# Shortening the kernel's tail: where the fallback flag is loaded, and how the last two output parts get their third layer norm

A Trainium2 kernel in raw Bass, reviewed for correctness before it was run.

## The reference

~~~python
import numpy as np
import jax
import jax.numpy as jnp
def _softmax(x, axis=-1):
    return jax.nn.softmax(x, axis=axis)
def _gelu(x):
    return jax.nn.gelu(x, approximate=True)
def _silu(x):
    return jax.nn.silu(x)
def _sigmoid(x):
    return jax.nn.sigmoid(x)
def _layernorm(x, axis=-1, eps=1e-05):
    m = jnp.mean(x, axis=axis, keepdims=True)
    v = jnp.var(x, axis=axis, keepdims=True)
    return (x - m) / jnp.sqrt(v + eps)
def _scatter_add(tgt, idx, src, axis=0):
    return tgt.at[idx].add(src)
def _segment_sum(src, seg, n):
    return jax.ops.segment_sum(src, seg, n)
kernel_name = 'mk_sandwich_d1_jaxref_r4_3895c6'
def setup_inputs(seed: int=0):
    np.random.seed(seed)
    _w = jnp.asarray
    def _L0_attn_setup():
        import jax, jax.numpy as jnp
        import numpy as np
        import math
        B, S, D = (4, 512, 256)
        H = 16
        HD = D // H
        DL = 64
        LAMBDA_DECAY = 0.01
        key = jax.random.key(seed)
        ks = jax.random.split(key, 8)
        sc = lambda fan_in: 1.0 / math.sqrt(fan_in)
        return {'x': jax.random.normal(ks[0], (B, S, D), dtype=jnp.float32), 'W_q': jax.random.normal(ks[1], (D, D), dtype=jnp.float32) * sc(D), 'W_k': jax.random.normal(ks[2], (D, D), dtype=jnp.float32) * sc(D), 'W_v': jax.random.normal(ks[3], (D, D), dtype=jnp.float32) * sc(D), 'W_o': jax.random.normal(ks[4], (D, D), dtype=jnp.float32) * sc(D), 'W_down_kv': jax.random.normal(ks[5], (D, DL), dtype=jnp.float32) * sc(D), 'W_up_k': jax.random.normal(ks[6], (DL, D), dtype=jnp.float32) * sc(DL), 'W_up_v': jax.random.normal(ks[7], (DL, D), dtype=jnp.float32) * sc(DL)}
    _L0_attn_in = _L0_attn_setup()
    def _L0_ffn_setup():
        import jax, jax.numpy as jnp
        import numpy as np
        HIDDEN = 256
        N_ROUTED = 16
        N_SHARED = 2
        TOP_K = 2
        MID_R = HIDDEN // 4
        MID_S = HIDDEN // 2
        key = jax.random.key(seed)
        ks = jax.random.split(key, 8)
        s = 0.02
        return {'x': jax.random.normal(ks[0], (2, 256, HIDDEN), dtype=jnp.float32), 'router_w': jax.random.normal(ks[1], (HIDDEN, N_ROUTED), dtype=jnp.float32) * s, 'wg_r': jax.random.normal(ks[2], (N_ROUTED, HIDDEN, MID_R), dtype=jnp.float32) * s, 'wu_r': jax.random.normal(ks[3], (N_ROUTED, HIDDEN, MID_R), dtype=jnp.float32) * s, 'wd_r': jax.random.normal(ks[4], (N_ROUTED, MID_R, HIDDEN), dtype=jnp.float32) * s, 'wg_s': jax.random.normal(ks[5], (N_SHARED, HIDDEN, MID_S), dtype=jnp.float32) * s, 'wu_s': jax.random.normal(ks[6], (N_SHARED, HIDDEN, MID_S), dtype=jnp.float32) * s, 'wd_s': jax.random.normal(ks[7], (N_SHARED, MID_S, HIDDEN), dtype=jnp.float32) * s}
    _L0_ffn_in = _L0_ffn_setup()
    _d = {'L0_attn_x': _L0_attn_in['x'], 'L0_attn_W_q': _L0_attn_in['W_q'], 'L0_attn_W_k': _L0_attn_in['W_k'], 'L0_attn_W_v': _L0_attn_in['W_v'], 'L0_attn_W_o': _L0_attn_in['W_o'], 'L0_attn_W_down_kv': _L0_attn_in['W_down_kv'], 'L0_attn_W_up_k': _L0_attn_in['W_up_k'], 'L0_attn_W_up_v': _L0_attn_in['W_up_v'], 'L0_ffn_router_w': _L0_ffn_in['router_w'], 'L0_ffn_wg_r': _L0_ffn_in['wg_r'], 'L0_ffn_wu_r': _L0_ffn_in['wu_r'], 'L0_ffn_wd_r': _L0_ffn_in['wd_r'], 'L0_ffn_wg_s': _L0_ffn_in['wg_s'], 'L0_ffn_wu_s': _L0_ffn_in['wu_s'], 'L0_ffn_wd_s': _L0_ffn_in['wd_s']}
    _x0 = _d['L0_attn_x']
    _d['L0_attn_x'] = jax.random.normal(jax.random.fold_in(jax.random.key(seed), 1), (2, 2048, 256), dtype=_x0.dtype)
    del _x0
    return _d
def reference(L0_attn_x, L0_attn_W_q, L0_attn_W_k, L0_attn_W_v, L0_attn_W_o, L0_attn_W_down_kv, L0_attn_W_up_k, L0_attn_W_up_v, L0_ffn_router_w, L0_ffn_wg_r, L0_ffn_wu_r, L0_ffn_wd_r, L0_ffn_wg_s, L0_ffn_wu_s, L0_ffn_wd_s):
    def _L0_attn_ref(x, W_q, W_k, W_v, W_o, W_down_kv, W_up_k, W_up_v):
        import jax, jax.numpy as jnp
        import numpy as np
        import math
        B, S, D = (4, 512, 256)
        H = 16
        HD = D // H
        DL = 64
        LAMBDA_DECAY = 0.01
        b, s, d = x.shape
        q = x @ W_q
        k = x @ W_k
        v = x @ W_v
        latent_kv = (k + v) @ W_down_kv
        k_rec = (latent_kv @ W_up_k).reshape(b, s, H, HD).transpose(0, 2, 1, 3)
        v_rec = (latent_kv @ W_up_v).reshape(b, s, H, HD).transpose(0, 2, 1, 3)
        qh = q.reshape(b, s, H, HD).transpose(0, 2, 1, 3)
        scores = jnp.einsum('bhqd,bhkd->bhqk', qh, k_rec) / math.sqrt(d)
        t = jnp.arange(s, dtype=jnp.float32)
        decay = jnp.exp(-LAMBDA_DECAY * jnp.abs(t[:, None] - t[None, :]))
        scores = scores * decay[None, None, :, :]
        attn = jax.nn.softmax(scores, axis=-1)
        out = jnp.einsum('bhqk,bhkd->bhqd', attn, v_rec)
        out = out.transpose(0, 2, 1, 3).reshape(b, s, d)
        return out @ W_o
    def _L0_ffn_ref(x, router_w, wg_r, wu_r, wd_r, wg_s, wu_s, wd_s):
        import jax, jax.numpy as jnp
        import numpy as np
        HIDDEN = 256
        N_ROUTED = 16
        N_SHARED = 2
        TOP_K = 2
        MID_R = HIDDEN // 4
        MID_S = HIDDEN // 2
        orig_shape = x.shape
        flat = x.reshape(-1, orig_shape[-1])
        gs = jnp.einsum('td,ndm->tnm', flat, wg_s)
        us = jnp.einsum('td,ndm->tnm', flat, wu_s)
        out = jnp.einsum('tnm,nmd->td', jax.nn.silu(gs) * us, wd_s)
        logits = (flat @ router_w).astype(jnp.float32)
        probs = jax.nn.softmax(logits, axis=-1)
        weights, indices = jax.lax.top_k(probs, TOP_K)
        weights = weights / (weights.sum(axis=-1, keepdims=True) + 1e-09)
        weights = weights.astype(x.dtype)
        comb = jnp.sum(jax.nn.one_hot(indices, N_ROUTED, dtype=x.dtype) * weights[..., None], axis=1)
        g = jnp.einsum('td,edm->tem', flat, wg_r)
        u = jnp.einsum('td,edm->tem', flat, wu_r)
        h = jax.nn.silu(g) * u
        h = h * comb[:, :, None]
        out = out + jnp.einsum('tem,emd->td', h, wd_r)
        return out.reshape(orig_shape)
    x = L0_attn_x
    x = x + _layernorm(_L0_attn_ref(_layernorm(x, axis=-1), L0_attn_W_q, L0_attn_W_k, L0_attn_W_v, L0_attn_W_o, L0_attn_W_down_kv, L0_attn_W_up_k, L0_attn_W_up_v), axis=-1)
    x = x + _layernorm(_L0_ffn_ref(_layernorm(x, axis=-1), L0_ffn_router_w, L0_ffn_wg_r, L0_ffn_wu_r, L0_ffn_wd_r, L0_ffn_wg_s, L0_ffn_wu_s, L0_ffn_wd_s), axis=-1)
    return x
_drawn_inputs = setup_inputs
def setup_inputs(seed=0):
    import zlib
    import numpy as np
    out = dict(_drawn_inputs(seed))
    spreads = {}
    factors = {}
    for name, (base, spread) in spreads.items():
        noise = np.random.default_rng([zlib.crc32(name.encode()), seed]).standard_normal(out[name].shape)
        drawn = base * np.exp(spread * noise) if base else spread * noise
        out[name] = jnp.asarray(drawn.astype(out[name].dtype))
    for name, factor in factors.items():
        out[name] = (out[name] * factor).astype(out[name].dtype)
    return out
~~~

## The kernel before

This version passed the check below.

Parts that the change does not touch are left out, as marked.

~~~python
import numpy as np
import concourse.bass as bass
from concourse import mybir
from contextlib import ExitStack
F32 = mybir.dt.float32
U32 = mybir.dt.uint32
I32 = mybir.dt.int32
BF16 = mybir.dt.bfloat16
F32R = mybir.dt.float32r
ALU = mybir.AluOpType
ACT = mybir.ActivationFunctionType
AX = mybir.AxisListType
P = 128
B, S, D = 2, 2048, 256
T = B * S
H, HD = 16, 16
LAT = 64
DECAY = 0.01
KD = D // P
STRIP = 32
KT = S // P
CH = 512
QC = S // CH
CT = CH // P
NB = T // CH
NE, MR = 16, 64
NSH, MS = 2, 128
HT = (NSH * MS + NE * MR) // P
EPT = P // MR
LN_EPS = 1e-5
TOP_EPS = 1e-9
SAFE = 60.0
STACK_ROWS = 6 * HD
STACK_DMAS = 12
TILE_ROWS = 4 * HD
HALVES_DMAS = 16
BF16_ONES = float(np.array([0x3F803F80], np.uint32).view(np.float32)[0])
PRIME = 2
NT = 48
ROWS_X = NE * S
FLAGS = 936
def aligned(at):
    return (at + 31) // 32 * 32
def emit(nc, io):
    ctx = ExitStack()
    with ctx:
        sb = lambda n, s, d=F32: ctx.enter_context(nc.sbuf_tensor(n, s, d))
        given = []
        def sem(n):
            given.append(nc.alloc_semaphore(n))
            return given[-1]
        ident = sb("ident", [P, P])
        small = sb("small", [P, 2096])
        xT = sb("xT", [P, KD, T])
        V_all = sb("V_all", [P, B * H, KT, HD])
        decay = sb("decay", [P, 2, S])
        w_qk = sb("w_qk", [P, 2, KD, D])
        w_unit = sb("w_unit", [P, 2, KD, P])
        stack_at = aligned(nc.sbuf_base)
        stack = sb("stack", [P, 2, 4, S], BF16)
        part = sb("part", [P, 2, 2, 3, CH], BF16)
        work_at = aligned(nc.sbuf_base)
        work = sb("work", [P, 17408])
        K_st = nc.alloc_sbuf_tensor_at("K_st", [P, 2, 2, S], F32R, offset=stack_at)
        Q_st = nc.alloc_sbuf_tensor_at("Q_st", [P, 2, 2, S // 2], F32R, offset=work_at + 4 * 3 * S)
        ps = ctx.enter_context(nc.psum_tensor("ps", [P, 8, CH], F32))
        dram = lambda n, s: nc.dram_tensor(n, s, F32, kind="Internal").ap()
        attn_dram = dram("attn_dram", [T, D])
        halves_dram = nc.dram_tensor("halves_dram", [4, B * H, HD, 2, S], F32, kind="Internal").ap()
        xs_dram = [dram(f"xs_dram{b}", [ROWS_X, D]) for b in range(B)]
        y_dram = [dram(f"y_dram{b}", [NT * P, D]) for b in range(B)]
        parts_dram = nc.dram_tensor("parts_dram", [4, 3, B * H, HD, S], BF16, kind="Internal").ap()
        common = dict(nc=nc, io=io, sem=sem, ident=ident, xT=xT, V_all=V_all, decay=decay, small=small,
                      w_qk=w_qk, w_unit=w_unit, stack=stack, part=part, work=work, ps=ps,
                      attn_dram=attn_dram, parts_dram=parts_dram, xs_dram=xs_dram, y_dram=y_dram, halves_dram=halves_dram, K_st=K_st, Q_st=Q_st)
        late_keys = prologue(**common)
        layer(**common, attend=attention, late_keys=late_keys)
        flags = small[:, FLAGS:FLAGS + B * H // 2 + 1].bitcast(I32)
        beyond = nc.values_load(flags[0:1, 0:1], min_val=0, max_val=1)
        with nc.If(beyond == 1):
            nc.all_engine_barrier()
            nc.clear_and_free_semaphores(given)
            nc.all_engine_barrier()
            common["sem"] = lambda n: nc.alloc_semaphore("s_" + n)
            prologue_shifted(**common)
            layer(**common, attend=attention_shifted)
def carve(t, at, *shape):
    n = int(np.prod(shape))
    v = t[:, at:at + n]
    names = "abcd"[:len(shape)]
    if len(shape) > 1:
        v = v.rearrange(f"p ({' '.join(names)}) -> p {' '.join(names)}", **{k: s for k, s in zip(names[1:], shape[1:])})
    return v
def diagonal_masks(small):
    return carve(small, 1840, P), carve(small, 1968, P)
def chunk_at(c):
    return slice(c * CH, (c + 1) * CH) if isinstance(c, int) else bass.ds(c * CH, CH)
def store_parts(sp, parts_dram, part, rows, cols, which, done):
    for a in range(2):
        dst = parts_dram[2 * which + a].rearrange("i h d s -> i (h d) s")[:, rows, cols]
        sp.dma_start(dst.rearrange("i r s -> r i s"), part[:, which, a]).then_inc(done, 16)
def load_stack(sp, stack, parts_dram, m, par, done):
    for kind in range(4):
        src = parts_dram[kind].rearrange("i h d s -> i (h d) s")[:, bass.ds(m * HD, HD)]
        for pt, row, count in ((0, 0, 3), (1, 3, 2), (2, 5, 1)):
            parts = src[pt:pt + 1].to_broadcast([count, HD, S]) if kind < 2 else src[0:count]
            sp.dma_start(stack[row * HD:(row + count) * HD, par, kind, :], parts).then_inc(done, 16)
def store_halves(sp, halves_dram, part, rows, c, which, done):
    at = (c % 2) * (S // 2) + (c // 2) * CH if which == 0 else c * CH
    cols = slice(at, at + CH) if isinstance(at, int) else bass.ds(at, CH)
    for a in range(2):
        dst = halves_dram[2 * which + a].rearrange("h d i s -> (h d) i s")[rows, :, cols]
# ... lines 113 to 138 left out
def prologue(nc, io, sem, ident, xT, V_all, decay, small, w_qk, w_unit, K_st, Q_st, work, ps, halves_dram, **_):
# ... lines 140 to 175 left out
    with nc.Block() as block:
# ... lines 177 to 211 left out
        def _(pool):
            nc.gpsimd.memset(mhalf, -0.5).then_inc(half_set, 1)
            pool.wait_ge(half_set, 1)
            def low_parts(k):
# ... lines 216 to 218 left out
            for n in range(NB):
                pool.wait_ge(var_eps, n + 1)
                nc.gpsimd.tensor_tensor(rs[:, n], ve[:, n], mhalf, ALU.pow).then_inc(shift_c, 1)
                pool.wait_ge(shift_c, n + 1)
                nc.gpsimd.tensor_tensor(shift[:, n], neg_mean[:, n], rs[:, n], ALU.mult).then_inc(rstd, 1)
                if n == 1:
                    pool.wait_ge(eff_sb, 1)
# ... lines 226 to 236 left out
        def _(dve):
# ... lines 238 to 257 left out
            for n in range(NB):
                dve.wait_ge(x_in[n % 4], 16 * (n // 4 + 1))
                for j in range(CT):
                    i = nc.vector.bn_stats(bn[:, n, j], xin[n % 4][:, j])
                i.then_inc(stats, 1)
                dve.wait_ge(stats, n + 1)
                for j in range(CT):
                    i = nc.vector.bn_aggr(mv[:, n, j], bn[:, n, j])
                i.then_inc(aggr, 1)
                dve.wait_ge(aggr, n + 1)
                nc.vector.tensor_scalar(neg_mean[:, n], mv[:, n, :, 0], -1.0, None, ALU.mult)
                nc.vector.tensor_scalar(ve[:, n], mv[:, n, :, 1], LN_EPS, None, ALU.add).then_inc(var_eps, 1)
                if n == 1:
                    dve.wait_ge(eff_ps, 1)
# ... lines 272 to 331 left out
        def _(act):
# ... lines 333 to 336 left out
            def normalise(n):
                act.wait_ge(rstd, n + 1)
                if n >= 2:
                    act.wait_ge(xT_ps, 2 * (n - 1))
# ... lines 341 to 367 left out
def attention(nc, sem, ident, xT, V_all, decay, small, w_qk, w_unit, K_st, Q_st, work, ps, attn_dram, halves_dram, first_block, late_keys, **_):
# ... lines 369 to 381 left out
    FALL, RISE = 0, 1
    ACC = 6
# ... lines 384 to 389 left out
    NSTEP = KT
    HALF = S // 2
    NHALF = 2 * NSTEP
    NPAIR = B * H // 2
    PPU = P // HD // 2
    SCALE = 1.0 / D ** 0.5
    PREPS = 2 * (NPAIR - PPU)
# ... lines 397 to 429 left out
    with nc.Block() as block:
        @block.sync
        def _(sp):
            def store_att(it):
                wait(sp, "att_sb", 2 * it + 2)
                dst = attn_dram.rearrange("(b t p) (u d) -> b u p t d", b=B, p=P, d=2 * HD)
                sp.dma_start(dst[bass.ds(it // (H // 2), 1), bass.ds(it % (H // 2), 1)].rearrange("b u p t d -> p (b u t) d"), att).then_inc(s_["att_out"], 16)
            def pair(it, prep, first, last):
                for par in range(2):
                    n = it * 2 + par
# ... lines 440 to 469 left out
        def _(pool):
# ... lines 471 to 476 left out
            values(0, 0)
            def pair(it, prep, first, last):
                for par in range(2):
                    n = it * 2 + par
# ... lines 481 to 494 left out
        def _(dve):
# ... lines 496 to 530 left out
            def set_flag():
                dve.wait_ge(bd_all, 1)
                nc.vector.tensor_tensor(bound_new[:, 0:1], bound_all[:, 0:1], bound_all[:, 1:2], ALU.mult).then_inc(bd_link, 1)
                dve.wait_ge(bd_link, 1)
                nc.vector.tensor_scalar(flags[:, 0:1], bound_new[:, 0:1], SAFE, None, ALU.is_gt).then_inc(flag, 1)
            def pair(it, prep, first, last):
                for par in range(2):
                    n = it * 2 + par
# ... lines 539 to 563 left out
        def _(pe):
# ... lines 565 to 586 left out
            def transposes(m, par):
# ... lines 588 to 590 left out
                i.then_inc(s_["oT_ps"], 1)
            def pair(it, prep, first, last):
                for par in range(2):
                    n = it * 2 + par
# ... lines 595 to 599 left out
                    for s in range(NSTEP):
                        if first and par == 0 and s and s % CT == 0:
                            pe.wait_ge(late_keys[s // CT], 16 * 8)
                        scores(par, n, s, 0)
                        if s >= 2:
# ... lines 605 to 635 left out
        def _(act):
            first_block["scalar_start"](act)
            prime(act, "exp_done")
            def pair(it, prep, first, last):
                for par in range(2):
                    n = it * 2 + par
# ... lines 642 to 664 left out
def prologue_shifted(nc, io, sem, ident, xT, V_all, decay, small, w_qk, w_unit, stack, part, work, ps, parts_dram, **_):
# ... lines 666 to 698 left out
    with nc.Block() as block:
# ... lines 700 to 730 left out
        def _(pool):
            nc.gpsimd.memset(mhalf, -0.5).then_inc(half_set, 1)
            pool.wait_ge(half_set, 1)
            for n in range(NB):
                pool.wait_ge(var_eps, n + 1)
                nc.gpsimd.tensor_tensor(rs[:, n], ve[:, n], mhalf, ALU.pow).then_inc(shift_c, 1)
                pool.wait_ge(shift_c, n + 1)
                nc.gpsimd.tensor_tensor(shift[:, n], neg_mean[:, n], rs[:, n], ALU.mult).then_inc(rstd, 1)
                if n == 1:
                    pool.wait_ge(eff_sb, 1)
                    nc.gpsimd.tensor_copy(w_unit[:, :, :, :], w_qk[:, :, :, 0:P]).then_inc(w_set, 1)
                if n >= NB - 4:
                    if n == NB - 4:
                        pool.wait_ge(w_set, 1)
                    pool.wait_ge(rstd, n + 1)
                    par, kind, value = ((0, 0, 0.0), (0, 2, BF16_ONES), (1, 0, 0.0), (1, 2, BF16_ONES))[n - (NB - 4)]
                    rows = stack[STACK_ROWS:P, par, kind:kind + 2, :].rearrange("p a s -> p (a s)").bitcast(F32)
# ... lines 748 to 750 left out
        def _(dve):
# ... lines 752 to 777 left out
            for n in range(NB):
                dve.wait_ge(x_in[n % 4], 16 * (n // 4 + 1))
                for j in range(CT):
                    i = nc.vector.bn_stats(bn[:, n, j], xin[:, n % 4, j])
                i.then_inc(stats, 1)
                dve.wait_ge(stats, n + 1)
                for j in range(CT):
                    i = nc.vector.bn_aggr(mv[:, n, j], bn[:, n, j])
                i.then_inc(aggr, 1)
                dve.wait_ge(aggr, n + 1)
                nc.vector.tensor_scalar(neg_mean[:, n], mv[:, n, :, 0], -1.0, None, ALU.mult)
                nc.vector.tensor_scalar(ve[:, n], mv[:, n, :, 1], LN_EPS, None, ALU.add).then_inc(var_eps, 1)
                if n == 1:
                    dve.wait_ge(eff_ps, 1)
# ... lines 792 to 851 left out
        def _(act):
# ... lines 853 to 856 left out
            def normalise(n):
                act.wait_ge(rstd, n + 1)
                if n >= 2:
                    act.wait_ge(xT_ps, 2 * (n - 1))
# ... lines 861 to 876 left out
def attention_shifted(nc, sem, ident, xT, V_all, decay, small, w_qk, w_unit, stack, part, work, ps, attn_dram, parts_dram, first_block, **_):
# ... lines 878 to 896 left out
    QL, QU, KL, KU = range(4)
    ACC = 6
# ... lines 899 to 905 left out
    NSTEP = KT
    HALF = S // 2
    NHALF = 2 * NSTEP
    NPAIR = B * H // 2
    PPU = P // HD // 2
    ROWS = 6 * HD
    SCALE = 1.0 / D ** 0.5
# ... lines 913 to 949 left out
    with nc.Block() as block:
        @block.sync
        def _(sp):
# ... lines 953 to 962 left out
            guarded(sp, 0, lambda: shift_rows(0, 0), {"mx_rows": 6 * 16})
            def pair(it, prep, first, last):
                for par in range(2):
                    n = it * 2 + par
# ... lines 967 to 995 left out
        def _(pool):
# ... lines 997 to 1020 left out
            pool.wait_ge(vg_set, 3)
            def pair(it, prep, first, last):
                for par in range(2):
                    n = it * 2 + par
# ... lines 1025 to 1038 left out
        def _(dve):
# ... lines 1040 to 1059 left out
            def set_flag(slot):
# ... lines 1061 to 1063 left out
                at = flags[:, slot:slot + 1] if isinstance(slot, int) else flags[:, bass.ds(slot, 1)]
                nc.vector.tensor_scalar(at, bound_new[:, 0:1], SAFE, None, ALU.is_gt).then_inc(s_["flag"], 1)
            def normalise(m, par):
                wait(dve, "pv_done", (m + 1) * NSTEP)
# ... lines 1068 to 1085 left out
            def maxima(m, par, bank):
# ... lines 1087 to 1096 left out
                wait(dve, "mx_all", m + 1)
                nc.vector.tensor_scalar(mneg[:, 0:KT], mneg[:, 0:KT], -1.0, None, ALU.mult).then_inc(s_["mx_neg"], 1)
                wait(dve, "mxT_ps", m + 1)
                if not isinstance(m, int) or m:
# ... lines 1101 to 1120 left out
            guarded(dve, 0, lambda: maxima(0, 0, ACC + 1), counts)
            def pair(it, prep, first, last):
                for par in range(2):
                    n = it * 2 + par
# ... lines 1125 to 1142 left out
        def _(pe):
# ... lines 1144 to 1202 left out
            guarded(pe, 0, lambda: maxima(0, 0, ACC + 1), counts)
            def pair(it, prep, first, last):
                for par in range(2):
                    n = it * 2 + par
# ... lines 1207 to 1252 left out
        def _(act):
            first_block["scalar_start"](act)
            prime(act, "exp_done", "dexp")
            def pair(it, prep, first, last):
                for par in range(2):
                    n = it * 2 + par
# ... lines 1259 to 1280 left out
def layer(nc, io, sem, ident, xT, V_all, decay, small, w_qk, w_unit, stack, part, work, ps, attn_dram, xs_dram, y_dram, attend, **rest):
    SG, SU, DOWN, GU, TR, R = 0, 1, (2, 3), (4, 7), 5, 6
# ... lines 1283 to 1328 left out
    AFTER_ATT = 1088
# ... lines 1330 to 1355 left out
    out_done = [sem(f"out_done{i}") for i in range(2)]
    def need(eng, s, v):
        if v > 0:
            eng.wait_ge(s, v)
# ... lines 1360 to 1365 left out
    PARTS = [(n, 0, CT) for n in range(NB - 1)] + [(NB - 1, 0, CT // 2), (NB - 1, CT // 2, CT // 2)]
    tiles_of_part = lambda q: [PARTS[q][0] * CT + PARTS[q][1] + j for j in range(PARTS[q][2])]
    NP = NT // 2
    ORDER = [("T1", 1), ("LA", 2), ("EX", 0), ("KX", 0), ("Y", 1), ("TP", 0, 0), ("TP", 0, 1), ("RK", 0), ("U", 0, 0), ("PL", 0), ("CA", 0),
             ("S1", 1), ("SC", 0, 0), ("U", 0, 1), ("N1", 1, 0), ("N1", 1, 1), ("LX", 2), ("H", 0, 0), ("S2", 1), ("H", 0, 1), ("N2", 1), ("SC", 0, 1)]
    for r in (1, 2):
        ORDER += [("T1", r + 1), ("LA", r + 2), ("D", r - 1, 0), ("Y", r + 1), ("Z", r - 1, 0), ("T2", r), ("D", r - 1, 1), ("SC", r - 1, 2), ("S1", r + 1),
                  ("SC", r - 1, 3), ("LG", r), ("Z", r - 1, 1), ("N1", r + 1, 0), ("N1", r + 1, 1), ("LX", r + 2), ("U", r, 0), ("EX", r), ("U", r, 1), ("S2", r + 1),
                  ("TP", r, 0), ("TP", r, 1), ("H", r, 0), ("RK", r), ("H", r, 1), ("N2", r + 1), ("PL", r), ("CA", r), ("SC", r, 0), ("SC", r, 1)]
    ORDER += [("D", 2, 0), ("SC", 2, 2), ("T2", 3), ("Z", 2, 0), ("T1", 4), ("LA", 5), ("LG", 3), ("Y", 4), ("EX", 3), ("D", 2, 1), ("S1", 4), ("SC", 2, 3), ("Z", 2, 1),
              ("TP", 3, 0), ("TP", 3, 1), ("N1", 4, 0), ("U", 3, 0), ("RK", 3), ("N1", 4, 1), ("LX", 5), ("PL", 3), ("S2", 4), ("SC", 3, 0), ("N2", 4)]
    ORDER += [("T1", 5), ("LA", 6), ("TB", 0, 0), ("TB", 0, 1), ("T2", 4), ("SC", 3, 1), ("H", 3, 0), ("Y", 5), ("LG", 4), ("SC", 3, 2), ("S1", 5), ("SC", 3, 3), ("U", 3, 1),
              ("TB", 0, 2), ("TB", 0, 3), ("EX", 4), ("N1", 5, 0), ("N1", 5, 1), ("LX", 6), ("H", 3, 1), ("FE", 0), ("TP", 4, 0), ("D", 3, 0), ("Z", 3, 0), ("D", 3, 1),
              ("S2", 5), ("TP", 4, 1), ("Z", 3, 1), ("RK", 4), ("N2", 5), ("PL", 4), ("CA", 4), ("SC", 4, 0), ("SC", 4, 1)]
    for r, i in ((5, -1), (6, 5)):
        ORDER += [("T1", r + 1), ("LA", r + 2), ("P", 0, i), ("T2", r), ("FR", 0, 2 * r - 10), ("P", 0, i + 1), ("LG", r), ("Y", r + 1), ("EX", r), ("FR", 0, 2 * r - 9),
                  ("P", 0, i + 2), ("SC", r - 1, 2), ("S1", r + 1), ("SC", r - 1, 3), ("P", 0, i + 3), ("TP", r, 0), ("N1", r + 1, 0), ("P", 0, i + 4),
                  ("N1", r + 1, 1), ("LX", r + 2), ("TP", r, 1), ("RK", r), ("S2", r + 1), ("P", 0, i + 5), ("PL", r), ("CA", r), ("N2", r + 1), ("SC", r, 0), ("SC", r, 1)]
    ORDER += [("SC", 6, 2), ("SC", 6, 3), ("P", 0, 11), ("T2", 7), ("P", 0, 12), ("LG", 7), ("EX", 7), ("P", 0, 13), ("TP", 7, 0), ("P", 0, 14), ("TP", 7, 1), ("RK", 7), ("P", 0, 15), ("PL", 7)]
    ORDER += [("SC", 7, j) for j in range(CT)]
    ORDER += [("P", 0, 16), ("TB", 1, 0), ("P", 0, 17), ("TB", 1, 1), ("P", 0, 18), ("TB", 1, 2), ("P", 0, 19), ("TB", 1, 3), ("P", 0, 20), ("FR", 1, 0), ("P", 0, 21),
              ("FR", 1, 1), ("P", 0, 22), ("FR", 1, 2), ("P", 0, 23), ("FE", 1), ("FR", 1, 3), ("U", 4, 0), ("P", 0, 24), ("H", 4, 0), ("P", 0, 25), ("U", 4, 1)]
    behind = {i: [] for i in range(-1, NP + 12)}
    behind[-1] += [("H", 4, 1)]
    behind[0] += [("D", 4, 0), ("Z", 4, 0)]
    behind[1] += [("D", 4, 1), ("Z", 4, 1)]
    for n, i in enumerate((7, 12, 17, 22)):
        for j in range(CT):
            behind[5 * n + j - 1].append(("GA", n, j))
        for k in range(4):
            behind[i + k].append(("SM", n, k))
        behind[i + 4] += [("ST", n, 0)]
        behind[i + 5] += [("ST", n, 1), ("F3", n)]
        behind[i + 7].append(("N3", n, 0))
        behind[i + 8].append(("N3", n, 1))
        behind[i + 9].append(("AD", n))
    for i in range(-1, NP + 2):
        ORDER += [("P", 1, i)] + behind[i]
    gathers = lambda n: [("GA", n, j) for j in range(CT)]
    sums = lambda q: [("SM", q, k) for k in range(4)]
    stats = lambda q: [("ST", q, 0), ("ST", q, 1)]
    norm = lambda q: [("N3", q, 0), ("N3", q, 1)]
    last = behind[NP + 2] + behind[NP + 3]
    ORDER += gathers(4) + [("U", 5, 0)] + last + [("H", 5, 0), ("U", 5, 1)] + gathers(5) + norm(3) + [("H", 5, 1), ("U", 6, 0), ("AD", 3), ("D", 5, 0), ("D", 5, 1), ("Z", 5, 0), ("Z", 5, 1), ("U", 6, 1)]
    ORDER += sums(4) + [("H", 6, 0)] + stats(4) + [("F3", 4)] + gathers(6) + [("U", 7, 0), ("H", 6, 1), ("D", 6, 0)] + norm(4) + [("D", 6, 1), ("Z", 6, 0), ("Z", 6, 1), ("U", 7, 1)]
    ORDER += sums(5) + [("H", 7, 0), ("AD", 4)] + stats(5) + [("F3", 5)] + gathers(7) + [("H", 7, 1), ("D", 7, 0), ("D", 7, 1)] + norm(5) + [("Z", 7, 0), ("Z", 7, 1)]
    ORDER += sums(6) + [("AD", 5)] + stats(6) + [("F3", 6)] + norm(6)
    ORDER += sums(7) + stats(7) + [("F3", 7), ("AD", 6)] + norm(7) + sums(8) + stats(8) + [("F3", 8), ("AD", 7)] + norm(8) + [("AD", 8)]
    uses = {"T1": (T1, T1 + 1), "Y": (Y, Y + 1), "T2": (T2, T2 + 1), "LG": (LG,), "RK": (RK,)}
    sequence = [(0, u) for u in range(RK)]
    for what, n, *_ in ORDER:
        sequence += [(n, u) for u in uses.get(what, ())]
    turn = {ru: i for i, ru in enumerate(sequence)}
    PAIRED = turn[(6, T1)]
    def up_banks(r, h):
        if h == 0 or r == 4:
            return SG, SU
        return (GU[0], DOWN[0]) if r < 4 else GU
    def down_banks(r):
        return (SG, SU) if r <= 4 else (TR, R) if r == 6 else DOWN
    def copies(i):
        return sum(u < LG for _, u in sequence[:i])
    def copied(eng, r, use):
        eng.wait_ge(r_cp, copies(turn[(r, use)] + 1))
    def taken(eng, i):
        need(eng, r_cp, copies(i))
        need(eng, r_dv, i - copies(i))
    def bank_of(i):
        if i < RK:
            return R
        return (R, TR if i < PAIRED else SG)[i % 2]
    def load_attention(sp, m):
        need(sp, r_ps, turn[(m - 1, T1 + 1)] + 1 if m else 0)
        if m == 4:
            sp.wait_ge(*att_stored)
        sp.dma_start(at_in, a_dram[:, m]).then_inc(a_in, 16)
    def load_x(sp, m):
        need(sp, x1_sb, m)
        sp.dma_start(x_in, x_dram[:, m]).then_inc(xr_in, 16)
    def router(pe, r, use):
# ... lines 1446 to 1507 left out
    def second_norm(act, r):
# ... lines 1509 to 1514 left out
        for j in range(CT):
            i_ = nc.scalar.activation(xn[r % 2][:, j], x1_of(r)[:, j], ACT.Identity, bias=shift2[:, j:j + 1], scale=rstd[1][:, j:j + 1])
        i_.then_inc(xn_sb, 1)
    def keep_x1(act, r):
        act.wait_ge(xn_sb, 1)
# ... lines 1520 to 1523 left out
    def first_factors(pool, r):
        pool.wait_ge(ve1, r + 1)
        nc.gpsimd.tensor_tensor(rstd[0], var[0], mhalf, ALU.pow).then_inc(rs1, 1)
    def second_factors(pool, r):
        pool.wait_ge(ve2, r + 1)
        need(pool, xn_sb, r)
        nc.gpsimd.tensor_tensor(rstd[1], var[1], mhalf, ALU.pow).then_inc(rs2, 1)
        pool.wait_ge(rs2, r + 1)
        nc.gpsimd.tensor_tensor(shift2, neg_mean, rstd[1], ALU.mult).then_inc(sh2, 1)
    linked = [0]
    def link(dve, ins):
# ... lines 1535 to 1545 left out
    def first_statistics(dve, r):
        copied(dve, r, Y + 1)
        statistics(dve, 0, lambda j: y[:, j])
        nc.vector.tensor_tensor(var[0], var[0], mv[0][:, :, 1], ALU.add).then_inc(ve1, 1)
    def first_norm(dve, r):
        dve.wait_ge(rs1, r + 1)
        for j in range(CT):
            i_ = nc.vector.tensor_scalar(y[:, j], y[:, j], mv[0][:, j, 0:1], rstd[0][:, j:j + 1], ALU.subtract, ALU.mult)
        i_.then_inc(yn_sb, 1)
    def first_sum(dve, r):
        dve.wait_ge(yn_sb, r + 1)
        dve.wait_ge(xr_in, r * 16 + 16)
        nc.vector.tensor_tensor(x1_of(r), y, x_in, ALU.add).then_inc(x1_sb, 1)
    def second_statistics(dve, r):
# ... lines 1560 to 1562 left out
        nc.vector.tensor_scalar(neg_mean, mv[1][:, :, 0], -1.0, None, ALU.mult)
        nc.vector.tensor_tensor(var[1], var[1], mv[1][:, :, 1], ALU.add).then_inc(ve2, 1)
    def bc(v, w):
        return v.unsqueeze(2).to_broadcast([P, CT, w])
# ... lines 1567 to 1574 left out
    def top_picks(dve, r):
# ... lines 1576 to 1581 left out
        for j in range(CT):
            i_ = nc.vector.max_index(idx[:, j], top[:, j], ex[:, j])
        i_.then_inc(idx_sb, 1)
    def top_weights(dve, r):
        dve.wait_ge(idx_sb, r + 1)
# ... lines 1587 to 1682 left out
    CONSTANTS = 8 * 16
# ... lines 1684 to 1696 left out
    def gpsimd_start(pool):
        nc.gpsimd.memset(mhalf, -0.5).then_inc(pool_set, 1)
        pool.wait_ge(pool_set, 1)
    def gpsimd_first(pool, s):
# ... lines 1701 to 1738 left out
    IN_TABLE = "experts are sums of NE - 1 comparisons, rows are bounded by their expert's last tile"
    def pair_no(b, i):
        return b * NP + i
    PAIRS = B * NP
    with nc.Block() as block:
        @block.sync
        def _(sp):
# ... lines 1746 to 1771 left out
            def store(q):
                n, first, count = PARTS[q]
                sp.wait_ge(res_sb, q + 1)
                sp.dma_start(out_dram[:, n, first:first + count], res[q % 2][:, 0:count]).then_inc(out_done[q % 2], 16)
            for what, n, *at in ORDER:
                if what == "LA" and n < NB:
# ... lines 1778 to 1783 left out
                elif what == "P":
                    if at[0] >= 0:
                        fetch(n, at[0] + 3)
                    keep(n, at[0] - 2)
                elif what == "AD":
                    store(n)
            for par in range(2):
                sp.wait_ge(out_done[par], 16 * len(PARTS[par::2]))
        @block.gpsimd
        def _(pool):
            def few_calls(done, t, i):
                if t >= 0:
                    n = t // CT
                    pool.wait_ge(done[n % 2][i], 16 * (CT * (n // 2) + t % CT + 1))
            def scatter(r, j):
                if j == 0:
                    pool.wait_ge(zero_in, 16 * B)
                    pool.wait_ge(put_sb, r + 1)
                    pool.wait_ge(xn_sb, r + 1)
                for i in range(2):
                    few_calls(put_done, r * CT + j - 1, i)
                    at = put_at[:, r * CT + j, i:i + 1]
                    nc.gpsimd.indirect_dma_start(xs_dram[r // 4], bass.IndirectOffsetOnAxis(ap=at, axis=0), xn[r % 2][:, j], None).then_inc(put_done[r % 2][i], 16)
            def fetched(n, j, i):
                return yg_last[i] if n == PARTS[-1][0] and j >= PARTS[-1][1] else yg_in[n % 2][i]
            def gather(n, j):
                b = n // 4
                if n % 4 == 0 and j == 0:
                    pool.wait_ge(get_sb, b + 1)
                    for par in range(2):
                        pool.wait_ge(y_out[par], 16 * NP // 2 * (b + 1))
                if j == 0:
                    need(pool, sum_sb, 2 * (n - 1))
                for i in range(2):
                    if n < 4:
                        few_calls(yg_in, n * CT + j - 1, i)
                    at = get_at[:, n * CT + j, i:i + 1]
                    nc.gpsimd.indirect_dma_start(yg[n % 2][:, j, i], None, y_dram[b], bass.IndirectOffsetOnAxis(ap=at, axis=0)).then_inc(fetched(n, j, i), 16)
            def third_factors(q):
                _, _, count = PARTS[q]
                pool.wait_ge(ve3, q + 1)
                need(pool, zn_sb, q)
                nc.gpsimd.tensor_tensor(rstd[2][:, 0:count], var[2][:, 0:count], mhalf[:, 0:count], ALU.pow).then_inc(rs3, 1)
                pool.wait_ge(rs3, q + 1)
                nc.gpsimd.tensor_tensor(shift3[:, 0:count], neg_mean3[:, 0:count], rstd[2][:, 0:count], ALU.mult).then_inc(sh3, 1)
            for what, n, *at in ORDER:
                if what == "S1":
                    first_factors(pool, n)
                elif what == "S2":
                    second_factors(pool, n)
                elif what == "SC":
                    scatter(n, at[0])
                elif what == "GA":
                    gather(n, at[0])
                elif what == "F3":
                    third_factors(n)
        @block.scalar
        def _(act):
            experts = {}
            def silu(r, h):
                if r == 0 and h == 0:
                    act.wait_ge(*att_stored)
                act.wait_ge(sg_ps, 2 * r + h + 1)
                need(act, hid_sb, 2 * (r - 1) + h + 1 if r else 0)
                nc.scalar.activation(gate_s[h], ps[:, up_banks(r, h)[0]], ACT.Silu).then_inc(silu_sb, 1)
            def keep_sums(r, half):
                act.wait_ge(sd_ps, 2 * r + half + 1)
                dst = zs[:, r * CT + 2 * half:r * CT + 2 * half + 2]
                nc.scalar.copy(dst, ps[:, down_banks(r)[half]].rearrange("p (j d) -> p j d", j=2)).then_inc(zs_sb, 1)
            def slot(b, i):
                if 0 <= i < NP:
                    g = pair_no(b, i)
                    act.wait_ge(gu_ps, g + 1)
                    need(act, hr_sb, g - 1)
                    gates = ps[:, GU[g % 2], 0:2 * P].rearrange("p (a i m) -> p a i m", a=2, i=2)[:, :, 0]
                    nc.scalar.activation(gate_r[:, g % 2], gates, ACT.Silu).then_inc(gate_sb, 1)
# ... lines 1860 to 1862 left out
                    if i % 2 == 0:
                        _, values = nc.values_load_multi_w_load_instructions(exp_tab[0:1, b, 2 * i:2 * i + 4], engines=[mybir.EngineType.Activation], min_val=0,
                                                                             max_val=(NE - 1) * 2 * MR, skip_runtime_bounds_check_because=IN_TABLE)
                        experts[i], experts[i + 1] = values[1], values[3]
                    need(act, dn_ps, g - 1)
                    nc.scalar.copy(w_b[MR:P, g % 2], w_dr[MR:P, bass.ds(experts[i] * 2, D)]).then_inc(wb_sb, 1)
                if 0 <= i - 2 < NP:
# ... lines 1870 to 1873 left out
            def third_norm(q, half):
                tiles = tiles_of_part(q)
                if half == 0:
                    act.wait_ge(sh3, q + 1)
                for j in range(half * len(tiles) // 2, (half + 1) * len(tiles) // 2):
                    t = tiles[j]
                    i_ = nc.scalar.activation(zs[:, t], zs[:, t], ACT.Identity, bias=shift3[:, j:j + 1], scale=rstd[2][:, j:j + 1])
                if half:
                    i_.then_inc(zn_sb, 1)
            for what, n, *at in ORDER:
                if what in ("T1", "Y", "T2"):
# ... lines 1885 to 2003 left out
        def _(dve):
            def hidden(r, h):
                dve.wait_ge(su_ps, 2 * r + h + 1)
                dve.wait_ge(silu_sb, 2 * r + h + 1)
                need(dve, sd_ps, 2 * r)
                nc.vector.tensor_tensor(hid_s[:, h], gate_s[h], ps[:, up_banks(r, h)[1]], ALU.mult).then_inc(hid_sb, 1)
            def slot(b, i):
                if 0 <= i + 1 < NP:
                    g = pair_no(b, i + 1)
                    dve.wait_ge(tr_ps, g + 1)
                    need(dve, gu_ps, g - 1)
                    nc.vector.tensor_copy(xsT[:, g % 2].rearrange("p k a t -> p (k a t)"), ps[:, TR]).then_inc(tr_sb, 1)
                if 0 <= i - 1 < NP:
                    g = pair_no(b, i - 1)
                    dve.wait_ge(hT_ps, g + 1)
                    need(dve, dn_ps, g - 1)
                    nc.vector.tensor_copy(hT[:, g % 2], ps[:, GU[g % 2], 2 * P:3 * P]).then_inc(hT_sb, 1)
                if 0 <= i < NP:
                    g = pair_no(b, i)
                    dve.wait_ge(gate_sb, g + 1)
                    need(dve, hT_ps, g - 1)
                    ups = ps[:, GU[g % 2], 0:2 * P].rearrange("p (a i m) -> p a i m", a=2, i=2)[:, :, 1]
                    nc.vector.tensor_tensor(hid_r[:, g % 2], gate_r[:, g % 2], ups, ALU.mult).then_inc(hr_sb, 1)
            def add_result(q, i, half):
                n, first, count = PARTS[q]
                tiles = tiles_of_part(q)
                if i == 0 and half == 0:
                    for choice in range(2):
                        if first:
                            dve.wait_ge(yg_last[choice], 16 * count)
                        else:
                            dve.wait_ge(yg_in[n % 2][choice], 16 * (CT * (n // 2) + count))
                    dve.wait_ge(zs_sb, 2 * n + 2)
                if i:
                    dve.wait_ge(first_sb, 2 * q + half + 1)
                for t in tiles[half * count // 2:(half + 1) * count // 2]:
                    i_ = nc.vector.scalar_tensor_tensor(zs[:, t], yg[n % 2][:, t % CT, i], wts[:, t, i:i + 1], zs[:, t], ALU.mult, ALU.add)
                i_.then_inc(sum_sb if i else first_sb, 1)
            def third_sums(q):
                dve.wait_ge(sum_sb, 2 * q + 2)
                need(dve, sh3, q)
                for j, t in enumerate(tiles_of_part(q)):
                    i_ = nc.vector.bn_stats(bn[2][:, j], zs[:, t])
                i_.then_inc(bn3_sb, 1)
            def third_statistics(q):
                _, _, count = PARTS[q]
                dve.wait_ge(bn3_sb, q + 1)
                nc.vector.memset(var[2], LN_EPS)
                for j in range(count):
                    i_ = nc.vector.bn_aggr(mv[2][:, j], bn[2][:, j])
                link(dve, i_)
                nc.vector.tensor_scalar(neg_mean3[:, 0:count], mv[2][:, 0:count, 0], -1.0, None, ALU.mult)
                nc.vector.tensor_tensor(var[2][:, 0:count], var[2][:, 0:count], mv[2][:, 0:count, 1], ALU.add).then_inc(ve3, 1)
            def result(q):
                n, _, count = PARTS[q]
                tiles = tiles_of_part(q)
                at = slice(tiles[0], tiles[0] + count)
                dve.wait_ge(zn_sb, q + 1)
                if n == 0:
                    dve.wait_ge(x1_kept, 1)
                need(dve, out_done[q % 2], 16 * (q // 2))
                nc.vector.tensor_tensor(res[q % 2][:, 0:count], zs[:, at], x1[:, at, :], ALU.add).then_inc(res_sb, 1)
            for what, n, *at in ORDER:
                if what == "S1":
                    first_statistics(dve, n)
                elif what == "N1":
                    if at[0] == 0:
                        first_norm(dve, n)
                    else:
                        first_sum(dve, n)
                elif what == "S2":
                    second_statistics(dve, n)
                elif what == "EX":
                    logits_less_max(dve, n)
                elif what == "TP":
                    if at[0] == 0:
                        top_picks(dve, n)
                    else:
                        top_weights(dve, n)
                elif what == "PL":
                    place(dve, n)
                elif what == "CA":
                    carry_on(dve, n)
                elif what == "H":
                    hidden(n, at[0])
                elif what == "P":
                    slot(n, at[0])
                elif what == "TB":
# ... lines 2092 to 2117 left out
_INS = ["L0_attn_x", "L0_attn_W_q", "L0_attn_W_k", "L0_attn_W_v", "L0_attn_W_o", "L0_attn_W_down_kv", "L0_attn_W_up_k",
        "L0_attn_W_up_v", "L0_ffn_router_w", "L0_ffn_wg_r", "L0_ffn_wu_r", "L0_ffn_wd_r", "L0_ffn_wg_s", "L0_ffn_wu_s",
        "L0_ffn_wd_s"]
def constants():
# ... lines 2122 to 2129 left out
    route = np.concatenate([pack(above).view(np.float32), pack(np.ones((P, P))).view(np.float32), np.tile(line, (P, 1)).astype(np.float32)], axis=1)
    out = {"c_ident": np.eye(P), "c_decay": decay, "c_diag": np.stack([diag, diag.T]), "c_route": route, "c_zero": np.zeros((P, D))}
    return {k: np.ascontiguousarray(v, dtype=np.float32) for k, v in out.items()}
def kernel(**inputs):
# ... lines 2134 to 2139 left out
    for name, a in [(n, _np.ascontiguousarray(inputs[n])) for n in _INS] + list(constants().items()):
        arrays[f"in_{name}"] = a
        io[name] = nc.dram_tensor(f"in_{name}", a.shape, _mybir.dt.from_np(a.dtype), kind="ExternalInput").ap()
    io["out"] = nc.dram_tensor("out_0", (B, S, D), _mybir.dt.float32, kind="ExternalOutput").ap()
# ... lines 2144 to 2147 left out
~~~

## The change

The change takes work off the end of the kernel. The register load that decides whether the shifted-softmax fallback runs is issued before the main layer, so that only the branch remains at the end. For the last two half-size output parts, the third normalisation moves from ScalarE to VectorE as `(z - mean) * rstd`, which skips the `shift3` multiply on GpSimd and one cross-engine handoff. Each half part gets its own columns of `var[2]`, `rstd[2]` and `neg_mean3`.

~~~diff
--- before.py
+++ after.py
@@ -73,11 +73,11 @@
         common = dict(nc=nc, io=io, sem=sem, ident=ident, xT=xT, V_all=V_all, decay=decay, small=small,
                       w_qk=w_qk, w_unit=w_unit, stack=stack, part=part, work=work, ps=ps,
                       attn_dram=attn_dram, parts_dram=parts_dram, xs_dram=xs_dram, y_dram=y_dram, halves_dram=halves_dram, K_st=K_st, Q_st=Q_st)
         late_keys = prologue(**common)
-        layer(**common, attend=attention, late_keys=late_keys)
         flags = small[:, FLAGS:FLAGS + B * H // 2 + 1].bitcast(I32)
         beyond = nc.values_load(flags[0:1, 0:1], min_val=0, max_val=1)
+        layer(**common, attend=attention, late_keys=late_keys)
         with nc.If(beyond == 1):
             nc.all_engine_barrier()
             nc.clear_and_free_semaphores(given)
             nc.all_engine_barrier()
@@ -1409,9 +1409,9 @@
     ORDER += gathers(4) + [("U", 5, 0)] + last + [("H", 5, 0), ("U", 5, 1)] + gathers(5) + norm(3) + [("H", 5, 1), ("U", 6, 0), ("AD", 3), ("D", 5, 0), ("D", 5, 1), ("Z", 5, 0), ("Z", 5, 1), ("U", 6, 1)]
     ORDER += sums(4) + [("H", 6, 0)] + stats(4) + [("F3", 4)] + gathers(6) + [("U", 7, 0), ("H", 6, 1), ("D", 6, 0)] + norm(4) + [("D", 6, 1), ("Z", 6, 0), ("Z", 6, 1), ("U", 7, 1)]
     ORDER += sums(5) + [("H", 7, 0), ("AD", 4)] + stats(5) + [("F3", 5)] + gathers(7) + [("H", 7, 1), ("D", 7, 0), ("D", 7, 1)] + norm(5) + [("Z", 7, 0), ("Z", 7, 1)]
     ORDER += sums(6) + [("AD", 5)] + stats(6) + [("F3", 6)] + norm(6)
-    ORDER += sums(7) + stats(7) + [("F3", 7), ("AD", 6)] + norm(7) + sums(8) + stats(8) + [("F3", 8), ("AD", 7)] + norm(8) + [("AD", 8)]
+    ORDER += sums(7) + stats(7) + [("F3", 7), ("AD", 6)] + sums(8) + stats(8) + [("F3", 8), ("AD", 7), ("AD", 8)]
     uses = {"T1": (T1, T1 + 1), "Y": (Y, Y + 1), "T2": (T2, T2 + 1), "LG": (LG,), "RK": (RK,)}
     sequence = [(0, u) for u in range(RK)]
     for what, n, *_ in ORDER:
         sequence += [(n, u) for u in uses.get(what, ())]
@@ -1819,14 +1819,16 @@
                         few_calls(yg_in, n * CT + j - 1, i)
                     at = get_at[:, n * CT + j, i:i + 1]
                     nc.gpsimd.indirect_dma_start(yg[n % 2][:, j, i], None, y_dram[b], bass.IndirectOffsetOnAxis(ap=at, axis=0)).then_inc(fetched(n, j, i), 16)
             def third_factors(q):
-                _, _, count = PARTS[q]
+                _, first, count = PARTS[q]
+                at = slice(first, first + count)
                 pool.wait_ge(ve3, q + 1)
-                need(pool, zn_sb, q)
-                nc.gpsimd.tensor_tensor(rstd[2][:, 0:count], var[2][:, 0:count], mhalf[:, 0:count], ALU.pow).then_inc(rs3, 1)
-                pool.wait_ge(rs3, q + 1)
-                nc.gpsimd.tensor_tensor(shift3[:, 0:count], neg_mean3[:, 0:count], rstd[2][:, 0:count], ALU.mult).then_inc(sh3, 1)
+                need(pool, zn_sb, min(q, NB - 1))
+                nc.gpsimd.tensor_tensor(rstd[2][:, at], var[2][:, at], mhalf[:, at], ALU.pow).then_inc(rs3, 1)
+                if q < NB - 1:
+                    pool.wait_ge(rs3, q + 1)
+                    nc.gpsimd.tensor_tensor(shift3, neg_mean3, rstd[2], ALU.mult).then_inc(sh3, 1)
             for what, n, *at in ORDER:
                 if what == "S1":
                     first_factors(pool, n)
                 elif what == "S2":
@@ -2040,26 +2042,35 @@
                     i_ = nc.vector.scalar_tensor_tensor(zs[:, t], yg[n % 2][:, t % CT, i], wts[:, t, i:i + 1], zs[:, t], ALU.mult, ALU.add)
                 i_.then_inc(sum_sb if i else first_sb, 1)
             def third_sums(q):
                 dve.wait_ge(sum_sb, 2 * q + 2)
-                need(dve, sh3, q)
+                need(dve, sh3, min(q, NB - 1))
+                need(dve, rs3, q)
                 for j, t in enumerate(tiles_of_part(q)):
                     i_ = nc.vector.bn_stats(bn[2][:, j], zs[:, t])
                 i_.then_inc(bn3_sb, 1)
             def third_statistics(q):
-                _, _, count = PARTS[q]
+                _, first, count = PARTS[q]
+                at = slice(first, first + count)
                 dve.wait_ge(bn3_sb, q + 1)
-                nc.vector.memset(var[2], LN_EPS)
+                nc.vector.memset(var[2][:, at], LN_EPS)
                 for j in range(count):
                     i_ = nc.vector.bn_aggr(mv[2][:, j], bn[2][:, j])
                 link(dve, i_)
-                nc.vector.tensor_scalar(neg_mean3[:, 0:count], mv[2][:, 0:count, 0], -1.0, None, ALU.mult)
-                nc.vector.tensor_tensor(var[2][:, 0:count], var[2][:, 0:count], mv[2][:, 0:count, 1], ALU.add).then_inc(ve3, 1)
+                nc.vector.tensor_scalar(neg_mean3[:, at], mv[2][:, 0:count, 0], -1.0, None, ALU.mult)
+                nc.vector.tensor_tensor(var[2][:, at], var[2][:, at], mv[2][:, 0:count, 1], ALU.add).then_inc(ve3, 1)
             def result(q):
                 n, _, count = PARTS[q]
                 tiles = tiles_of_part(q)
                 at = slice(tiles[0], tiles[0] + count)
-                dve.wait_ge(zn_sb, q + 1)
+                if q < NB - 1:
+                    dve.wait_ge(zn_sb, q + 1)
+                else:
+                    dve.wait_ge(rs3, q + 1)
+                    for j, t in enumerate(tiles):
+                        factor = PARTS[q][1] + j
+                        i_ = nc.vector.tensor_scalar(zs[:, t], zs[:, t], neg_mean3[:, factor:factor + 1], rstd[2][:, factor:factor + 1], ALU.add, ALU.mult)
+                    link(dve, i_)
                 if n == 0:
                     dve.wait_ge(x1_kept, 1)
                 need(dve, out_done[q % 2], 16 * (q // 2))
                 nc.vector.tensor_tensor(res[q % 2][:, 0:count], zs[:, at], x1[:, at, :], ALU.add).then_inc(res_sb, 1)
~~~

## The check

The check is the build for the chip, then a run in the instruction-level simulator with its race detector on. The run must end, and the outputs must be finite and agree with the reference within bounds. The ways it can end:

A. it passes
B. a data race: two accesses to the same memory (SBUF, PSUM or DRAM) that nothing orders, a PSUM bank conflict among them
C. a semaphore race: a wait that different increments can meet, or an increment or clear that is not ordered with a wait and can change what the wait sees
D. deadlock or hang: instructions wait on each other for ever, whether the build finds the cycle, the simulator stops, or the run times out
E. NaN or inf turns up in an output or on the way
F. wrong values: finite, but they differ from the reference by more than the check allows
G. a read of memory that was never written or still holds another tile's data, or an access out of bounds
H. the build refuses the kernel: no space, an operand or instruction that the hardware rules do not allow, or a check of the builder such as low-precision accumulation
I. the chip stops the program with an error

## The review, before the run

**Flag load, highest risk.** `flags` is `small[:, FLAGS:...]` viewed as int32. The only write shown on the normal path is in `set_flag()` in the VectorE program of `attention`: `nc.vector.tensor_scalar(flags[:, 0:1], bound_new[:, 0:1], SAFE, None, ALU.is_gt)`.

`attention` is reached only through `layer(**common, attend=attention, ...)`. The new order is `prologue`, `values_load(flags[0:1, 0:1], min_val=0, max_val=1)`, `layer`. `values_load` emits its loads where it is called, so every engine reads word 936 of partition 0 before `set_flag` has run. The register is not refreshed before `nc.If(beyond == 1)`.

No visible prologue line writes that word, although parts of the prologue are left out. If nothing there does, the simulator holds its NaN fill in that word. As int32 that is neither 0 nor 1, and the load does not pass `skip_runtime_bounds_check_because`, unlike the expert-table load. Leftover prologue floats would be equally bad. Only a zero written there earlier would let the run pass, and the fallback decision would still be meaningless.

A read/write race on the flag is less likely. Each engine loads its register before its attention work, and the bound covers all heads, so `set_flag` should come after work from every engine.

**Semaphore counts in the tail.** `PARTS` has nine entries: q=0..6 are full, q=7 covers columns 0:2 and q=8 covers columns 2:4.
- `zn_sb` now ends at 7, because `norm(7)` and `norm(8)` left `ORDER`. Its visible waits are `min(q, NB - 1)`, at most 7, and `result(q)` for q<7, also at most 7.
- `sh3` ends at 7. `third_sums` waits for at most 7, and `third_norm` now runs only to q=6.
- `rs3` still increments nine times. `result(7)` needs 8 and `result(8)` needs 9.
- `ve3` still reaches 9.

**Deadlock.** VectorE `stats(7)` needs `sh3` 7 from F3(6). F3(7) needs `zn_sb` 7 from `norm(6)`, which needs `sh3` 7. `stats(8)` needs `rs3` 8 from F3(7), which follows `stats(7)`. There is no cycle. SP still sees AD 6, 7, 8 in the order VectorE produces them.

**Buffers used again.**
- `var[2]`: the memset for q=7 follows `need(dve, rs3, q)`, so GpSimd has finished reading q=6. q=8 uses other columns.
- `rstd[2]`: GpSimd overwrites it for q=7 and q=8 only after `zn_sb` 7, when ScalarE has finished q=6. VectorE's q=7 reads are of 0:2, while GpSimd's q=8 write is to 2:4.
- `neg_mean3`: the q=7 write follows `sh3` 7. Nothing on GpSimd reads it after q=6.
- `bn[2]` and `mv[2]`, columns 0:2, are shared by q=7 and q=8. `rs3` 8 implies `ve3` 8, so the q=7 statistics have finished before q=8 overwrites them.
- `res`: q=7 needs `out_done[1]` at 48 and q=8 needs `out_done[0]` at 64. Both counts are met by earlier stores.

**Same-engine read after write.** The VectorE page of the Trainium skill warns that a per-partition scalar read straight after its write can be stale. Here `neg_mean3` passes through `ve3`, GpSimd and `rs3` before its use, and `link(dve, i_)` separates the in-place `zs` update from the final add.

**Numerics and operands.** `(zs + neg_mean3) * rstd[2]` equals the old affine form. `factor = PARTS[q][1] + j` gives 0,1 and then 2,3, matching the slices written. The `tensor_scalar` form matches the one in `first_norm`.

**Registers.** One more value per engine stays live across the layer. A refusal over registers is possible but unlikely.

The place that deserves least trust is the hoisted `values_load`. The likeliest first failure is the read of a flag word not yet written, with the range check on its value as the alternative.

A 0.19, B 0.08, C 0.02, D 0.03, E 0.05, F 0.03, G 0.44, H 0.05, I 0.11

Forecast: G.

## The result

The version read memory that it had not written, or went out of bounds.

~~~text
RuntimeError: Attempt to read data for sbuf tensor small (id: 7) accessed memory that's uninitialized
~~~

## The repair

A later version passed the same check. Against the failing version:

~~~diff
--- before.py
+++ after.py
@@ -68,21 +68,21 @@
         attn_dram = dram("attn_dram", [T, D])
         halves_dram = nc.dram_tensor("halves_dram", [4, B * H, HD, 2, S], F32, kind="Internal").ap()
         xs_dram = [dram(f"xs_dram{b}", [ROWS_X, D]) for b in range(B)]
         y_dram = [dram(f"y_dram{b}", [NT * P, D]) for b in range(B)]
         parts_dram = nc.dram_tensor("parts_dram", [4, 3, B * H, HD, S], BF16, kind="Internal").ap()
         common = dict(nc=nc, io=io, sem=sem, ident=ident, xT=xT, V_all=V_all, decay=decay, small=small,
                       w_qk=w_qk, w_unit=w_unit, stack=stack, part=part, work=work, ps=ps,
                       attn_dram=attn_dram, parts_dram=parts_dram, xs_dram=xs_dram, y_dram=y_dram, halves_dram=halves_dram, K_st=K_st, Q_st=Q_st)
         late_keys = prologue(**common)
+        layer(**common, attend=attention, late_keys=late_keys)
         flags = small[:, FLAGS:FLAGS + B * H // 2 + 1].bitcast(I32)
-        beyond = nc.values_load(flags[0:1, 0:1], min_val=0, max_val=1)
-        layer(**common, attend=attention, late_keys=late_keys)
+        beyond = nc.values_load(flags[0:1, 0:1], min_val=0, max_val=1, skip_runtime_bounds_check_because="it holds the outcome of a comparison, 0 or 1")
         with nc.If(beyond == 1):
             nc.all_engine_barrier()
             nc.clear_and_free_semaphores(given)
             nc.all_engine_barrier()
             common["sem"] = lambda n: nc.alloc_semaphore("s_" + n)
             prologue_shifted(**common)
             layer(**common, attend=attention_shifted)
 def carve(t, at, *shape):
     n = int(np.prod(shape))
@@ -1821,19 +1821,19 @@
                     nc.gpsimd.indirect_dma_start(yg[n % 2][:, j, i], None, y_dram[b], bass.IndirectOffsetOnAxis(ap=at, axis=0)).then_inc(fetched(n, j, i), 16)
             def third_factors(q):
                 _, first, count = PARTS[q]
                 at = slice(first, first + count)
                 pool.wait_ge(ve3, q + 1)
                 need(pool, zn_sb, min(q, NB - 1))
                 nc.gpsimd.tensor_tensor(rstd[2][:, at], var[2][:, at], mhalf[:, at], ALU.pow).then_inc(rs3, 1)
                 if q < NB - 1:
                     pool.wait_ge(rs3, q + 1)
-                    nc.gpsimd.tensor_tensor(shift3, neg_mean3, rstd[2], ALU.mult).then_inc(sh3, 1)
+                    nc.gpsimd.tensor_tensor(shift3[:, at], neg_mean3[:, at], rstd[2][:, at], ALU.mult).then_inc(sh3, 1)
             for what, n, *at in ORDER:
                 if what == "S1":
                     first_factors(pool, n)
                 elif what == "S2":
                     second_factors(pool, n)
                 elif what == "SC":
                     scatter(n, at[0])
                 elif what == "GA":
                     gather(n, at[0])
~~~

## Which parts matter

Each of these was run through the same check:

- only the part of the repair at lines 77 to 79 (from `flags = small[:, FLAGS:FLAGS + B * H // 2 + 1].bitcast(I32)`) of the failing version: passed the check
- only the part of the repair at lines 1830 to 1830 (from `nc.gpsimd.tensor_tensor(shift3, neg_mean3, rstd[2], ALU.mult).then_inc`) of the failing version: read memory that it had not written, or went out of bounds, as before

## Why

**The fault.** In the failing version `emit` runs these lines in this order:

- `late_keys = prologue(**common)`
- `flags = small[:, FLAGS:FLAGS + B * H // 2 + 1].bitcast(I32)`
- `beyond = nc.values_load(flags[0:1, 0:1], min_val=0, max_val=1)`
- `layer(**common, attend=attention, late_keys=late_keys)`

The word loaded is column `FLAGS = 936` of partition 0 of `small`. The only visible write to it on the normal path is in `set_flag()`, inside the VectorE program of `attention`: `nc.vector.tensor_scalar(flags[:, 0:1], bound_new[:, 0:1], SAFE, None, ALU.is_gt).then_inc(flag, 1)`.

`attention` reaches the program only through `layer(..., attend=attention, ...)`. Once the `layer` call has moved below the load, the reader comes before its only visible producer. The simulator follows which bytes have been written, and it stopped at the read: "Attempt to read data for sbuf tensor small (id: 7) accessed memory that's uninitialized". Together with the runs of parts below, this shows that nothing in the prologue, left-out lines included, had filled that word by then.

The new place cannot work however the engines are timed. `beyond` is loaded once into registers, and `nc.If(beyond == 1)` after `layer` uses those registers. Even a defined word would have given a decision taken before the bound was computed.

**What the runs of parts settle.** The message names `small` but no column, so alone it would leave other carvings of `small` open. The run with only the repair of lines 77 to 79 passed. The reworked tail was unchanged in that run, so the tail is not the cause. The run with only the `shift3` line repaired failed as before.

**Which repair lines act.** Moving `layer` back above the load is the cure: the flag is written by `attention` before it is read, as in the version that passed before the change.

The same group of lines adds `skip_runtime_bounds_check_because="it holds the outcome of a comparison, 0 or 1"`. That argument writes nothing to the word: with it, an early load would still read the word before anything had written it. The version before the change passed without it. Its stated reason fits `ALU.is_gt`, which produces 0 or 1. The two edits were not run apart: the old order without the argument together with the new tail is not run, and the early load with the argument is not run.

The `shift3[:, at]` line has nothing to do with the fault. It runs only for `q < NB - 1`, where every entry of `PARTS` is `(n, 0, CT)`, so `at` is `slice(0, 4)`. If `shift3`, `neg_mean3` and `rstd[2]` have `CT` columns, as their use suggests, this is the same instruction as before; their declarations are left out.

**Not settled.** The evidence does not show which engine's load raised the message. It also does not show how much time either placement saves.

## On a chip

Yes, by the code: the load would take whatever bytes stood in that word, and `nc.If(beyond == 1)` would branch on them. The shifted fallback could then be skipped when the bound exceeds `SAFE`, or run when it is not needed. What the word holds at kernel start, and what the range check does with a value outside 0 and 1, is not shown.

## The review in hindsight

The review was right in cause and in letter. The step that decided it was looking for the producer of the loaded word: it found `set_flag()` in `attention`, saw that `attention` is emitted only by `layer`, and read the new order as `prologue`, `values_load`, `layer`. It said openly that parts of the prologue were left out and that an earlier write there was possible; the run closed that question.

Its account of the tail as free of cycles and overwrites fits the run in which only lines 77 to 79 were repaired and the tail passed as it stood.

One sentence was too strong: "Only a zero written there earlier would let the run pass". A one would also be in range and would send the run through the fallback, which computes the layer again; whether that would pass was not run. This did not affect the forecast.

## What to carry to other kernels

When a register load is moved earlier, find the instruction that writes the loaded word and check that its completion is ordered before the load on each engine that loads. The producer may sit inside a function called by the very line the load has moved past. A register loaded once and tested later keeps the old value, so a late branch does not make an early load fresh. When a tool message names only a large shared tensor such as `small`, list the moved readers of that tensor first.
